# A change to a kernel

A Trainium2 kernel in raw Bass for eight cores. Each change is traced through the code before it is run; then its result is given, and at the end why.

## The inputs

From the reference program:

~~~python
kernel_name = 'mk_decoder_preln_d1_seqx_r8_8889a7'
~~~

The reference program's inputs, by name, type and shape, before any split over the cores:

~~~text
x: float32 [8, 256, 256]
ctx_2048: float32 [8, 1601, 256]
L0_attn_Wq: float32 [256, 2048]
L0_attn_Wk: float32 [256, 512]
L0_attn_Wv: float32 [256, 512]
L0_attn_Wo: float32 [2048, 256]
L0_xattn_q_w: float32 [256, 256]
L0_xattn_q_b: float32 [256]
L0_xattn_k_w: float32 [256, 256]
L0_xattn_k_b: float32 [256]
L0_xattn_v_w: float32 [256, 256]
L0_xattn_v_b: float32 [256]
L0_xattn_k_img_w: float32 [256, 256]
L0_xattn_k_img_b: float32 [256]
L0_xattn_v_img_w: float32 [256, 256]
L0_xattn_v_img_b: float32 [256]
L0_xattn_o_w: float32 [256, 256]
L0_xattn_o_b: float32 [256]
L0_xattn_norm_q_w: float32 [256]
L0_xattn_norm_k_w: float32 [256]
L0_xattn_norm_k_img_w: float32 [256]
L0_ffn_Wr: float32 [256, 8]
L0_ffn_Wg: float32 [8, 256, 256]
L0_ffn_Wu: float32 [8, 256, 256]
L0_ffn_Wd: float32 [8, 256, 256]
~~~

## The kernel

This version passes the check below. Parts that the changes do not touch are left out, as marked.

~~~python
import concourse.bass as bass
from concourse import mybir
from contextlib import ExitStack
F32 = mybir.dt.float32
BF16 = mybir.dt.bfloat16
F32R = mybir.dt.float32r
I32 = mybir.dt.int32
ALU = mybir.AluOpType
ACT = mybir.ActivationFunctionType
X_AXIS = mybir.AxisListType.X
P = 128
CORES, S, D = 8, 256, 256
NT = S // P
FT = D // P
LN_EPS, RMS_EPS = 1e-5, 1e-6
HQ, HKV, HD, WIN = 16, 4, 128, 64
NBLK = S // WIN
NSTEP = NBLK * 2
P_RING = 4
NH, XD = 16, 16
N_TXT, N_IMG = 1344, 257
NKEY = N_TXT + N_IMG
KT_TILES = -(-NKEY // P)
LAST = NKEY - (KT_TILES - 1) * P
MIX = N_TXT // P
HALF = N_TXT - MIX * P
NG = 4
HH = NH // 2
PHASES = [(0, 0), (1, 0), (0, 1), (1, 1)]
NPH = len(PHASES)
XSTEP = NPH * KT_TILES
PARTS = [(0, 0), (1, 0), (2, 0), (0, 1), (1, 1), (0, 2), (1, 2)]
QSLOT = [(0, 3), (3, 5), (5, 7)]
NPART = len(PARTS)
KROWS = XD * NPART
XROWS = KROWS + 2
MAXN = N_TXT // 3
MAX_CHUNKS = [(0, MAXN), (MAXN, MAXN), (2 * MAXN, MAXN), (N_TXT, N_IMG)]
NCHK = len(MAX_CHUNKS)
NO_SCORE = -3e38
XP_RING = 3
KW_RING = 3
CHUNKS = [(0, 2), (2, 4), (4, 6), (6, 8), (8, 10), (10, 11), (11, 13)]
NCH = len(CHUNKS)
NORM_BATCHES = [(0, 6), (6, 13)]
VW = XD + 1
E, F = 8, 256
W_OWN = 4
W_RAW = 2
NEWTON = 3
def kinds_of(t):
    return [(0, 0, P)] if t < MIX else [(0, 0, HALF), (1, HALF, P)] if t == MIX else [(1, 0, key_count(t))]
def chunk_of(t):
    return next((j, t - t0) for j, (t0, t1) in enumerate(CHUNKS) if t0 <= t < t1)
def v_slots(t):
    return (t,) if t < MIX else (MIX, MIX + 1) if t == MIX else (t + 1,)
def key_count(t):
    return LAST if t == KT_TILES - 1 else P
def chunk_keys(j):
    return CHUNKS[j][0] * P, min(CHUNKS[j][1] * P, NKEY)
def key_kinds(j):
    k0, k1 = chunk_keys(j)
    return [(w, max(k0, a), min(k1, b)) for w, a, b in ((0, 0, N_TXT), (1, N_TXT, NKEY)) if max(k0, a) < min(k1, b)]
COPIED = [(0, 2, 3, 5, 6), (3,), (3,), (3,)]
COPIES = [(ph, h) for ph in range(NPH) for h in COPIED[ph]]
def maxima(ph):
    out, behind = [], []
    for h in range(HH):
        units = [("mx", ph, h, c) for c in range(NCHK)]
        out += units[:2] + behind + units[2:]
        behind = [("hm", ph, h)] if h in COPIED[ph] else []
    return out + behind
FRONT = [(("ak", 0), 0), (("ak", 1), 1), (("aq", 0), 1), (("aq", 1), 1), (("ak", 2), 1), (("ak", 3), 2), (("vt", 0), 1), (("vt", 1), 0),
         (("aq", 2), 1), (("aq", 3), 2), (("aq", 4), 1), (("kind",), 0), (("aq", 5), 1), (("aq", 6), 0), (("aq", 7), 0)]
class Context:
    def __init__(self):
        self.made, self.squared = 0, 0
        self.after = [(6, g) for g in ([("kr", 0)], [], [("sc", 0)], [("kt", 0), ("sc", 1), ("ks", 0)],
                                       [("kp", 0), ("kt", 1), ("sc", 2), ("ks", 1)], [("kp", 1), ("kt", 2), ("ks", 2)])]
        self.after += [(13, g) for g in ([("kr", 1), ("kp", 2)], [], [("sc", 3)], [("kt", 3), ("sc", 4)],
                                         [("ks", 3), ("kt", 4), ("sc", 5)], [("ks", 4), ("kt", 5), ("kp", 3), ("sc", 6)],
                                         [("ks", 5), ("kt", 6), ("kp", 4)], [("ks", 6), ("kp", 5)],
                                         [("kp", 6), ("krow",)] + [("kd", g) for g in range(NG)])]
    def product(self):
        t = self.made
        self.made += 1
        j, i = chunk_of(t)
        last = t + 1 == CHUNKS[j][1]
        return [("kv", t)] + self.squares(t) + ([("ct", j + 2)] if last and j + 2 < NCH else [])
    def squares(self, until):
        out = [("sq", t) for t in range(self.squared, until)]
        self.squared = until
        return out
    def next(self):
        if not self.after or self.after[0][0] > self.made:
            return []
        need, group = self.after.pop(0)
        return (self.squares(need) if self.squared < need else []) + group
def schedule():
    context = Context()
    ev = [("ln",), ("ct", 0)] + context.product() + [("xt",), ("ct", 1)]
    for e, keys in FRONT:
        for _ in range(keys):
            ev += context.product()
        ev += [e] + context.next()
    early = maxima(0)
    def some(n):
        return [early.pop(0) for _ in range(min(n, len(early)))]
    behind = {3: [("o", 0, 0), ("o", 0, 1)], 4: [("o", 0, 2), ("o", 0, 3), ("x1", 0)], 5: [("xa", 0), ("xT", 0)], 6: [("q", 0), ("qsq", 0)],
              7: [("qr", 0)]}
    for i in range(-2, NSTEP):
        ev += [("n", i)] if i >= 0 else []
        ev += [("s", i + 2)] if i + 2 < NSTEP else []
        ev += [("v", i - 1)] if i == 4 else []
        ev += [("e", i + 1)] if 0 <= i + 1 < NSTEP else []
        ev += [("t", i)] if i >= 0 else []
        ev += [("v", i - 1)] if i >= 1 and i != 4 else []
        ev += context.next() + behind.get(i, [])
    while context.after:
        ev += context.next()
    ev += [("o", 1, 0), ("o", 1, 1), ("v", NSTEP - 1), ("qx", 0, 0), ("qx", 0, 1)]
    ev += [("o", 1, 2), ("qx", 0, 2), ("qx", 0, 3)] + some(8) + [("o", 1, 3)] + some(4) + [("x1", 1)]
    ev += some(5) + [("warm", 4, 5), ("xa", 1)] + some(2) + [("xT", 1)] + some(2) + [("q", 1), ("qsq", 1)]
    for e in some(len(early)):
        ev += [e] + ([("warm", 4, 1)] if e[0] == "mx" else [])
    ev += [("mred", 0), ("warm", 4, 13), ("mpost", 0), ("warm", 4, 8), ("qr", 1), ("wd", 0), ("wd", 1), ("wrd",), ("xb", 0), ("xb", 1)]
    mid = {s: [] for s in range(XSTEP)}
    end = {s: [] for s in range(XSTEP + 1)}
    for ph in range(1, NPH):
        s0, s1 = max(0, KT_TILES * (ph - 1) - 3), KT_TILES * ph - 3
        units = maxima(ph)
        for i, e in enumerate(units):
            at, part = divmod(i * (s1 - s0) * 3 // len(units), 3)
            (mid if part == 0 else end)[s0 + at].append(e)
        end[s1 - 1] += [("mred", ph)]
        end[s1] += [("mpost", ph)]
    for at, steps in ((2, [("qx", 1, 0), ("qx", 1, 1)]), (4, [("qx", 1, 2), ("qx", 1, 3)])):
        end[at] += steps
    for ph in range(NPH - 1):
        mid[KT_TILES * (ph + 1) + 2] += [("otr", ph)]
    for at, steps in ((30, [("atr", 0)]), (31, [("oproj", 0), ("ln3", 0)]), (34, [("ln3a", 0)]), (35, [("cT", 0)])):
        end[at] += steps
    for e, at in ((0, 9), (1, 17), (2, 25), (3, 33), (4, 40), (5, 45)):
        end[at] += [("ws", e), ("wd", e + W_RAW)]
    end[45] += [("wr",)]
    for s in range(XSTEP):
        ev += [("st", s)] + mid[s]
        if s:
            ev += [("pv", s - 1)]
        if s and s % KT_TILES == 0:
            ev += [("oev", s // KT_TILES - 1)]
        ev += end[s]
    ev += [("pv", XSTEP - 1), ("oev", NPH - 1), ("warm", 0, 3), ("otr", NPH - 1), ("warm", 0, 6), ("atr", 1), ("warm", 0, 2),
           ("oproj", 1), ("warm", 0, 18), ("ln3", 1), ("cT", 1), ("warm", 0, 3)]
    ev += [("gu", 0), ("router",), ("hi", 0), ("gates",)]
    for e in range(1, E - 1):
        ev += [("gu", e)] + ([("dn", e - 1)] if e < E - 2 else []) + [("hi", e)] + ([("ws", e + W_OWN + 1)] if e <= 2 else [])
    ev += [("gu", E - 1), ("dn", E - 3), ("hi", E - 1), ("dn", E - 2)] + [("dl", t) for t in range(NT)]
    return ev
SCHEDULE = schedule()
MISC1 = dict.fromkeys(("ct", "kv", "kt", "xT", "q", "qx", "mx", "mpost"), (6, 7))
MISC3 = dict.fromkeys(("mx", "mpost", "xT", "q", "qx", "otr", "atr", "oproj", "cT"), (4, 5, 7))
BANKS = [MISC1 | dict.fromkeys(("xt", "ak", "aq", "vt", "v"), (4, 5)) | {"s": (0, 1), "t": (2, 3)},
         MISC1 | {"v": (4,), "o": (5,), "s": (0, 1), "t": (2, 3), "mx": (0, 1, 2, 3)},
         MISC3 | {"st": (0, 2), "gu": (0, 2), "router": (7,), "dn": (4, 5), "dl": (5, 0)}]
O_BANK = 6
def bank_uses():
    used, turn, place, stretch, before = [0] * 8, {}, {}, 0, None
    for e in SCHEDULE:
        if e[0] == ("o", "st")[min(stretch, 1)] and stretch < 2:
# ... lines 171 to 181 left out
PLACE, USED_BEFORE = bank_uses()
def decoder_layer(nc, a, out):
    ctx = ExitStack()
    with ctx:
        def sb(name, shape, dt=F32, stack=ctx):
            return stack.enter_context(nc.sbuf_tensor(name, shape, dt))
        def sem(name):
            return ctx.enter_context(nc.semaphore(name))
        X = sb("X", [P, NT, D])
# ... lines 191 to 211 left out
        KS = [m[:, :].bitcast(BF16).rearrange("p (g h n) -> p g h n", g=2, h=4) for m in (ks01_made, ks23_wq)]
        QS = sb("QS", [P, NG, 4, S], BF16)
# ... lines 214 to 221 left out
        q_rstd = sb("q_rstd", [P, NT])
        xmax = sb("xmax", [P, NPH, HH, NCHK])
        mtop = sb("mtop", [P, 2, HH])
        mneg = sb("mneg", [P, 2 * HH])
        mT = sb("mT", [2 * HH, P], BF16)
        junk = sb("junk", [P, D])
        with ExitStack() as sa:
            XT = sb("XT", [P, FT, S], stack=sa)
            xT = XT
            made = ks01_made
            at = [k * FT * 2 * D for k in range(6)]
            xkv_w = [made[:, at[i]:at[i + 1]].rearrange("p (f n) -> p f n", f=FT) for i in range(2)]
            ctxT = made[:, at[2]:at[3]].rearrange("p (r f n) -> p r f n", r=2, f=FT)
            xkv_b = [made[:, at[3] + 2 * D * i:at[3] + 2 * D * (i + 1)] for i in range(2)]
            wk = made[:, at[4]:at[5]].rearrange("p (f n) -> p f n", f=FT)
            XN = made[:, at[5]:at[5] + NT * D].rearrange("p (t n) -> p t n", t=NT)
            maskf = made[:, at[5] + NT * D:at[5] + NT * D + 3 * P].rearrange("p (m n) -> p m n", m=3)
            kp = sb("kp", [P, 3, FT, NKEY], BF16, stack=sa)
            wq = ks23_wq[:, 0:FT * HQ * HD].rearrange("p (f n) -> p f n", f=FT)
            wv_vt = ks23_wq[:, FT * HQ * HD:FT * HQ * HD + FT * HKV * HD + HKV * S]
            wv = wv_vt[:, 0:FT * HKV * HD].rearrange("p (f n) -> p f n", f=FT)
            VT = wv_vt[:, FT * HKV * HD:].rearrange("p (h n) -> p h n", h=HKV)
            kw = wv_vt[:, 0:KW_RING * FT * 2 * P].rearrange("p (r f n) -> p r f n", r=KW_RING, f=FT)
            wo = sb("wo", [P, HQ, D], stack=sa)
            QT = sb("QT", [P, NBLK, HQ, WIN], stack=sa)
            KT = sb("KT", [P, HKV, S], stack=sa)
            V = sb("V", [P, 3, HKV * HD], stack=sa)
            PA = sb("PA", [P, P_RING, 512], stack=sa)
            PT = sb("PT", [P, 2, 512], stack=sa)
            OT = sb("OT", [P, HQ, S], stack=sa)
            mask = sb("mask", [P, 3, 4, P], BF16, stack=sa)
            rowmax = sb("rowmax", [P, P_RING, 4], stack=sa)
            negmax = sb("negmax", [P, P_RING, 4], stack=sa)
            rowsum = sb("rowsum", [P, P_RING, 4], stack=sa)
            rowinv = sb("rowinv", [P, P_RING, 4], stack=sa)
            norm_k = sb("norm_k", [P, 2, FT], stack=sa)
            ctxk = sb("ctxk", [P, KT_TILES, D], stack=sa)
            kindf = OT[0:2, :, :].rearrange("p h n -> p (h n)")[:, 0:NKEY]
            kind = qparts[0:2, :, :, :, :].rearrange("p u h i d -> p (u h i d)")[:, 0:NKEY]
            sumsq = sb("sumsq", [P, KT_TILES], stack=sa)
            k_rstd = sb("k_rstd", [P, KT_TILES], stack=sa)
        with ExitStack() as sc:
            attnT = sb("attnT", [P, FT, S], stack=sc)
            XN3 = sb("XN3", [P, NT, D], stack=sc)
            XT3 = sb("XT3", [P, 2, FT, S], F32R, stack=sc)
            silu = sb("silu", [P, 2, FT * S], stack=sc)
            hf = sb("hf", [P, 2, FT * S], stack=sc)
            hT = sb("hT", [P, 2, 2, FT, S], F32R, stack=sc)
            PX = sb("PX", [P, XP_RING, 2, 512], stack=sc)
            Osb = sb("Osb", [P, 2, S], stack=sc)
            copied = sb("copied", [P, 2, NCHK - 1, MAXN], BF16, stack=sc)
            attn = sb("attn", [P, NT, D], stack=sc)
            oinv = sb("oinv", [P, 2, 2, 4], stack=sc)
            otmp = sb("otmp", [P, 2, 64], stack=sc)
            wr = sb("wr", [P, FT, E], stack=sc)
            wrp = sb("wrp", [P, 2, FT, E], F32R, stack=sc)
            tri = sb("tri", [P, E, E], stack=sc)
            w3 = sb("w3", [P, W_RAW, 3, FT, F], stack=sc)
            w3p = [sb(f"w3p{k}", [P, 2, 3, FT, F], F32R, stack=sc) for k in range(W_OWN)] + w3p
            logit = sb("logit", [P, NT, E], stack=sc)
            prob = sb("prob", [P, NT, E], stack=sc)
            beats = sb("beats", [P, NT, E, E], stack=sc)
            ties = sb("ties", [P, NT, E, E], stack=sc)
            rank = sb("rank", [P, NT, E], stack=sc)
            gate = sb("gate", [P, NT, E], stack=sc)
            top = sb("top", [P, NT], stack=sc)
            topsum = sb("topsum", [P, NT], stack=sc)
        psum = ctx.enter_context(nc.psum_tensor("psum", [P, 8, 512], F32))
        bank = [psum[:, b, :] for b in range(8)]
        bank_full = [sem(f"bank_full{b}") for b in range(8)]
        bank_free = [sem(f"bank_free{b}") for b in range(8)]
        chain, pool_chain = sem("chain"), sem("pool_chain")
        load_x, load_ident, load_mask = sem("load_x"), sem("load_ident"), sem("load_mask")
        load_k, load_v, load_o = sem("load_k"), sem("load_v"), sem("load_o")
        load_q = [sem(f"load_q{q}") for q in range(4)]
        load_kind, load_norm, load_xq, load_xo = sem("load_kind"), sem("load_norm"), sem("load_xq"), sem("load_xo")
        load_xkv = [sem("load_xkv_txt"), sem("load_xkv_img")]
        load_kvb = [sem("load_kvb_txt"), sem("load_kvb_img")]
        exp_first = sem("exp_first")
        ctx_loaded = [sem(f"ctx_loaded{i}") for i in range(4)]
        const_ready = sem("const_ready")
        sums_cleared = sem("sums_cleared")
        v_init = sem("v_init")
        kind_cast, kind_rows = sem("kind_cast"), sem("kind_rows")
        xn_ready = sem("xn_ready")
        a_negmax, a_norm = sem("a_negmax"), sem("a_norm")
        sq_done, k_root, k_scaled = sem("sq_done"), sem("k_root"), sem("k_scaled")
        k_first, k_second, k_split = sem("k_first"), sem("k_second"), sem("k_split")
        ks_loaded = [sem(f"ks_loaded{g}") for g in range(NG)]
        b_xn, x_biased = sem("b_xn"), sem("x_biased")
        b_stats, b_root, q_root = sem("b_stats"), sem("b_root"), sem("q_root")
        qsq_done, q_parts, q_copied = sem("qsq_done"), sem("q_parts"), sem("q_copied")
        copied_part, copied_max = sem("copied_part"), sem("copied_max")
        mneg_ready, m_rows = sem("mneg_ready"), sem("m_rows")
        pv_done, o_evac, o_scaled = sem("pv_done"), sem("o_evac"), sem("o_scaled")
        c_stats, c_root = sem("c_stats"), sem("c_root")
        load_w = [sem(f"load_w{i}") for i in range(W_RAW)]
        load_r, wr_split = sem("load_r"), sem("wr_split")
        w_hi, w_late, w_lo = sem("w_hi"), sem("w_late"), sem("w_lo")
        c_xn, c_xhi, c_shift, c_exp = sem("c_xn"), sem("c_xhi"), sem("c_shift"), sem("c_exp")
        c_silu, c_hhi, c_hlo = sem("c_silu"), sem("c_hhi"), sem("c_hlo")
        stored = sem("stored")
        block = ctx.enter_context(nc.Block())
        def wait_full(eng, *e):
            b, n = PLACE[e]
            eng.wait_ge(bank_full[b], n + 1)
        def wait_read(eng, *e):
            b, n = PLACE[e]
            eng.wait_ge(bank_free[b], n + 1)
        def wait_all_read(eng, steps):
            last = {}
            for e in steps:
                b, n = PLACE[e]
                last[b] = max(last.get(b, 0), n + 1)
            for b, n in sorted(last.items()):
                eng.wait_ge(bank_free[b], n)
        def link_on(eng, semaphore):
            count = [0]
            def link(ins):
                count[0] += 1
                ins.then_inc(semaphore, 1)
                eng.wait_ge(semaphore, count[0])
            return link
        @block.sync
        def _(sp):
            def load_heads(w, n, h0, h1, done):
                sp.dma_start(w[:, :, h0 * HD:h1 * HD],
                             a[n][:, h0 * HD:h1 * HD].rearrange("(f p) n -> p f n", p=P)).then_inc(done, 16)
            def wt(name):
                return a[name].rearrange("(f p) n -> p f n", p=P)
            c_ = a["ctx"]
            def load_text(t0, t1, done):
                sp.dma_start(ctxk[:, t0:t1, :], c_[N_IMG + t0 * P:N_IMG + t1 * P, :].rearrange("(t p) d -> p t d", p=P)).then_inc(done, 16)
            def load_kv(i, s):
                sp.dma_start(xkv_w[i][:, :, 0:D], wt(f"wT_k{s}")).then_inc(load_xkv[i], 16)
                sp.dma_start(xkv_w[i][:, :, D:2 * D], wt(f"wT_v{s}")).then_inc(load_xkv[i], 16)
            def load_kv_bias(i, s):
                sp.dma_start(xkv_b[i][:, 0:D], a[f"L0_xattn_k{s}_b"].partition_broadcast(P)).then_inc(load_kvb[i], 16)
                sp.dma_start(xkv_b[i][:, D:2 * D], a[f"L0_xattn_v{s}_b"].partition_broadcast(P)).then_inc(load_kvb[i], 16)
# ... lines 361 to 391 left out
            for e in SCHEDULE:
# ... lines 393 to 401 left out
                elif kind_ == "kd":
                    g = arg[0]
                    half, r = divmod(g, 2)
                    for i, (pk, _) in enumerate(PARTS):
                        sp.dma_start(KS[half][XD * i:XD * (i + 1), r, :, :], kp[64 * r:64 * r + 64, pk, half, :]).then_inc(ks_loaded[g], 16)
                elif kind_ == "mpost":
                    wait_read(sp, *e)
                    half, qt = PHASES[arg[0]]
                    sp.dma_start(QS[KROWS:XROWS, 2 * half:2 * half + 2, :, qt * P:(qt + 1) * P].rearrange("p g h n -> p (g h) n"),
                                 mT[:, :]).then_inc(m_rows, 16)
                elif kind_ == "wrd":
                    sp.dma_start(wr[:, :, :], a["L0_ffn_Wr"].rearrange("(f p) n -> p f n", p=P)).then_inc(load_r, 16)
                    sp.dma_start(tri[:, :, :], a["c_tri"]).then_inc(load_r, 16)
                elif kind_ == "wd":
                    ex = arg[0]
                    if ex == 0:
                        wait_read(sp, "o", NT - 1)
                        for g in range(NG):
                            sp.wait_ge(ks_loaded[g], 16 * NPART)
                    if ex >= W_RAW:
                        sp.wait_ge(w_lo, ex - W_RAW + 1)
                    for j, n in enumerate(("L0_ffn_Wg", "L0_ffn_Wu", "L0_ffn_Wd")):
                        sp.dma_start(w3[:, ex % W_RAW, j, :, :], a[n][ex].rearrange("(f p) n -> p f n", p=P)).then_inc(load_w[ex % W_RAW], 16)
            for t in range(NT):
                wait_read(sp, "dl", t)
# ... lines 427 to 429 left out
        def _(pe):
            def product(dst, stationary, moving, first, last):
                for k, (s_, m_) in enumerate(((0, 0), (0, 1), (1, 0))):
                    mm = pe.matmul(dst, stationary(s_), moving(m_), start=first and k == 0, stop=last and k == 2)
                return mm
            def project(dst, w, head):
                for f in range(FT):
                    mm = pe.matmul(dst, w[:, f, head * HD:(head + 1) * HD], XT[:, f, :], start=(f == 0), stop=(f == FT - 1))
                return mm
            pe.wait_ge(load_ident, 16)
            OBv = bank[O_BANK].rearrange("p (k q) -> p k q", k=2)
            for e in SCHEDULE:
                kind_, arg = e[0], e[1:]
                e = e[:2] if kind_ == "o" else e
                if e in PLACE:
# ... lines 445 to 447 left out
                    dst, done = bank[b], bank_full[b]
                if kind_ == "warm":
                    b, n = arg
                    if b == 4:
# ... lines 452 to 577 left out
                elif kind_ == "mx":
# ... lines 579 to 585 left out
                    pe.matmul(dst[:, 0:kn], QS[0:KROWS, g, h % 4, qt * P:(qt + 1) * P], KS[half][0:KROWS, h // 4, h % 4, k0:k0 + kn],
                              start=True, stop=True).then_inc(done, 1)
                elif kind_ == "mpost":
                    pe.wait_ge(mneg_ready, arg[0] + 1)
                    pe.transpose(dst[0:2 * HH, 0:P], mneg[:, :], ident[:, :]).then_inc(done, 1)
# ... lines 591 to 605 left out
                elif kind_ == "pv":
# ... lines 607 to 616 left out
                    for v in v_slots(t):
                        for h in range(HH):
                            gg, r = divmod(h, 4)
                            mm = pe.matmul(OBv[32 * r:32 * r + VW, v // (MIX + 1), gg * P:(gg + 1) * P], Vc[0:kn, v, HH * half + h, :],
                                           PX[0:kn, s % XP_RING, gg, r * P:(r + 1) * P],
                                           start=(v == 0 and gg == 0), stop=(v == KT_TILES and gg == 1), skip_group_check=True,
                                           tile_position=(0, 32 * r))
# ... lines 624 to 684 left out
        def _(act):
# ... lines 686 to 688 left out
            for e in SCHEDULE:
# ... lines 690 to 694 left out
                if kind_ == "xt":
                    wait_full(act, *e)
                    act.activation(XT[:, :, :], src_f, ACT.Copy).then_inc(done, 1)
                elif kind_ == "kind":
                    act.wait_ge(load_kind, 16)
                    act.activation(kind, kindf, ACT.Copy).then_inc(kind_cast, 1)
                elif kind_ == "aq":
                    k = arg[0]
                    wait_full(act, *e)
                    act.activation(QT[:, :, 2 * k:2 * k + 2, :].rearrange("p b h q -> p h b q"),
                                   src.rearrange("p (h b q) -> p h b q", h=2, b=NBLK), ACT.Copy).then_inc(done, 1)
                elif kind_ == "e":
                    i = arg[0]
# ... lines 708 to 712 left out
                    for q in range(4):
                        ins = act.activation(PA[:, i % P_RING, q * P:(q + 1) * P], src[:, q * P:(q + 1) * P], ACT.Exp,
                                             bias=negmax[:, i % P_RING, q:q + 1], scale=1.0 / HD,
                                             accum_out=rowsum[:, i % P_RING, q:q + 1])
                    ins.then_inc(done, 1)
                elif kind_ == "t":
                    i = arg[0]
                    wait_full(act, *e)
                    if i >= 2:
                        wait_full(act, "v", i - 2)
                    act.activation(PT[:, i % 2, :], src, ACT.Copy).then_inc(done, 1)
                elif kind_ == "ct":
                    k0, k1 = chunk_keys(arg[0])
                    wait_full(act, *e)
                    act.activation(ctxT[:, arg[0] % 2, :, 0:k1 - k0], src_f[:, :, 0:k1 - k0], ACT.Copy).then_inc(done, 1)
                elif kind_ == "sq":
                    t = arg[0]
                    kn = key_count(t)
                    wait_read(act, "kv", t)
                    if t:
                        act.wait_ge(sq_done, t)
                    act.activation(junk[0:kn, :], ctxk[0:kn, t, :], ACT.Square, accum_out=sumsq[0:kn, t:t + 1]).then_inc(sq_done, 1)
                elif kind_ == "kt":
                    j = arg[0]
                    k0, k1 = chunk_keys(j)
                    wait_full(act, *e)
                    if j == 0:
                        act.wait_ge(load_norm, 64)
                    for w, s0, s1 in key_kinds(j):
                        for f in range(FT):
                            part = src_f[:, f, s0 - k0:s1 - k0]
                            ins = act.activation(kp[:, 0, f, s0:s1], part, ACT.Copy, scale=norm_k[:, w, f:f + 1])
                    ins.then_inc(k_first, 1)
                elif kind_ == "kp":
                    j = arg[0]
                    k0, k1 = chunk_keys(j)
                    wait_read(act, "kt", j)
                    act.activation(kp[:, 1, :, k0:k1], kw[:, j % KW_RING, :, 0:k1 - k0], ACT.Copy).then_inc(k_second, 1)
                elif kind_ == "xT":
                    u = arg[0]
                    wait_full(act, *e)
                    act.activation(xT[:, :, u * P:(u + 1) * P], src[:, 0:D].rearrange("p (f n) -> p f n", f=FT), ACT.Copy).then_inc(done, 1)
                elif kind_ == "qsq":
                    u = arg[0]
                    wait_read(act, "q", u)
                    if u == 0:
                        act.wait_ge(sq_done, KT_TILES)
                    else:
                        act.wait_ge(qsq_done, u)
                    act.activation(junk[:, :], qraw[:, u, :], ACT.Square, accum_out=sumsq_q[:, u:u + 1]).then_inc(qsq_done, 1)
                elif kind_ == "qr":
                    u = arg[0]
                    for i, (s0, s1) in enumerate(QSLOT):
                        act.wait_ge(q_parts, 3 * u + i + 1)
                        act.activation(qparts[:, u, :, s0 + 1:s1, :],
                                       qparts[:, u, :, s0:s0 + 1, :].to_broadcast([P, NH, s1 - s0 - 1, XD]), ACT.Copy).then_inc(q_copied, 1)
                elif kind_ == "qx":
                    u, g = arg
                    wait_full(act, *e)
                    act.activation(QS[0:KROWS, g, :, u * P:(u + 1) * P], src[0:KROWS, :].rearrange("p (h n) -> p h n", h=4),
                                   ACT.Copy).then_inc(done, 1)
                elif kind_ == "mx" and arg[:2] in COPIES and arg[2] < NCHK - 1:
                    i = COPIES.index(arg[:2])
                    wait_full(act, *e)
                    if i >= 2:
                        act.wait_ge(copied_max, i - 1)
                    act.activation(copied[:, i % 2, arg[2], :], src[:, 0:MAXN], ACT.Copy).then_inc(done, 1)
                elif kind_ == "st":
                    s = arg[0]
                    kn = key_count(s % KT_TILES)
                    wait_full(act, *e)
                    if s >= XP_RING:
                        act.wait_ge(pv_done, s - XP_RING + 1)
                    act.activation(PX[0:kn, s % XP_RING, :, :], psum[0:kn, b:b + 2, :], ACT.Exp, scale=float(XD) ** -0.5).then_inc(done, 1)
                elif kind_ == "oev":
                    g = arg[0]
                    act.wait_ge(pv_done, KT_TILES * (g + 1))
                    if g:
                        wait_full(act, "otr", g - 1)
                    act.activation(Osb[:, :, :], bank[O_BANK].rearrange("p (k q) -> p k q", k=2), ACT.Copy).then_inc(o_evac, 1)
                elif kind_ == "atr":
                    wait_full(act, *e)
                    act.activation(attnT[:, :, arg[0] * P:(arg[0] + 1) * P], src[:, 0:D].rearrange("p (f n) -> p f n", f=FT), ACT.Copy).then_inc(done, 1)
                elif kind_ == "wr":
                    act.wait_ge(load_r, 32)
                    act.activation(wrp[:, 0, :, :], wr[:, :, :], ACT.Copy).then_inc(wr_split, 1)
                elif kind_ == "ws" and arg[0] >= W_OWN + 2:
                    ex = arg[0]
                    act.wait_ge(load_w[ex % W_RAW], 48 * (ex // W_RAW + 1))
                    wait_full(act, "st", XSTEP - 1)
                    act.activation(w3p[ex][:, 0, :, :, :], w3[:, ex % W_RAW, :, :, :], ACT.Copy).then_inc(w_late, 1)
                elif kind_ == "cT":
                    wait_full(act, *e)
                    act.activation(XT3[:, 0, :, arg[0] * P:(arg[0] + 1) * P], src[:, 0:D].rearrange("p (f n) -> p f n", f=FT), ACT.Copy).then_inc(c_xhi, 1)
                elif kind_ == "router":
                    act.wait_ge(c_shift, 1)
                    act.activation(prob[:, :, :], logit[:, :, :], ACT.Exp).then_inc(c_exp, 1)
                elif kind_ == "gu":
                    ex = arg[0]
                    wait_full(act, *e)
                    act.activation(silu[:, ex % 2, :], bank[b], ACT.Silu).then_inc(c_silu, 1)
                elif kind_ == "hi":
                    ex = arg[0]
                    wait_read(act, "gu", ex)
                    if ex >= 2:
                        wait_full(act, "dn", ex - 2)
                    act.activation(hT[:, ex % 2, 0, :, :], hf[:, ex % 2, :].rearrange("p (m n) -> p m n", m=FT), ACT.Copy).then_inc(c_hhi, 1)
        @block.vector
        def _(dve):
            link = link_on(dve, chain)
            def inverse_root(src, scale, eps, n, result):
# ... lines 824 to 839 left out
            def layer_norm(tiles, dst):
                t0, t1 = tiles[0], tiles[-1] + 1
                for t in tiles:
                    ins = dve.bn_stats(stats[:, t, :], X[:, t, :])
                link(ins)
                for t in tiles:
                    ins = dve.bn_aggr(meanvar[:, t, :], stats[:, t, :])
                link(ins)
                inverse_root(meanvar[:, t0:t1, 1], 1.0, LN_EPS, len(tiles), rstd[:, t0:t1])
                for t in tiles:
                    ins = dve.tensor_scalar(dst[:, t, :], X[:, t, :], meanvar[:, t, 0:1], rstd[:, t:t + 1], ALU.subtract, ALU.mult)
                return ins
            dve.memset(xmax[:, :, :, :], NO_SCORE).then_inc(sums_cleared, 1)
            dve.memset(sumsq[:, :], 1.0).then_inc(sums_cleared, 1)
            dve.wait_ge(sums_cleared, 2)
            for e in SCHEDULE:
# ... lines 856 to 873 left out
                elif kind_ == "s":
                    r = arg[0] % P_RING
                    wait_full(dve, *e)
                    link(dve.tensor_reduce(rowmax[:, r, :], src.rearrange("p (q k) -> p q k", q=4), X_AXIS, ALU.max))
                    dve.tensor_scalar(negmax[:, r, :], rowmax[:, r, :], -1.0 / HD, None, ALU.mult).then_inc(a_negmax, 1)
                elif kind_ == "n":
# ... lines 880 to 922 left out
                    if j >= KW_RING:
                        dve.wait_ge(k_split, j - KW_RING + 1)
                    for w, s0, s1 in key_kinds(j):
                        for f in range(FT):
                            ins = dve.scalar_tensor_tensor(out=kw[:, j % KW_RING, f, s0 - k0:s1 - k0], in0=src_f[:, f, s0 - k0:s1 - k0],
                                                           scalar=norm_k[:, w, f:f + 1], in1=kp[:, 0, f, s0:s1], op0=ALU.mult, op1=ALU.subtract)
                    ins.then_inc(done, 1)
                elif kind_ == "x1":
                    u = arg[0]
                    wait_read(dve, "o", u)
                    link(dve.bn_stats(stats[:, u, :], X[:, u, :]))
                    dve.bn_aggr(meanvar[:, u, :], stats[:, u, :]).then_inc(b_stats, 1)
                elif kind_ == "xa":
                    u = arg[0]
                    dve.wait_ge(b_root, u + 1)
                    dve.tensor_scalar(xn[:, u, :], X[:, u, :], meanvar[:, u, 0:1], rstd[:, u:u + 1], ALU.subtract, ALU.mult).then_inc(b_xn, 1)
                elif kind_ == "q":
                    u = arg[0]
                    wait_full(dve, *e)
                    dve.tensor_tensor(qraw[:, u, :], src[:, 0:D], xq_b[:, :], ALU.add).then_inc(done, 1)
                elif kind_ == "qr":
                    u = arg[0]
                    if u == 0:
                        dve.wait_ge(kind_rows, 32)
                    dve.wait_ge(q_root, u + 1)
                    part = [qparts[:, u, :, s0, :] for s0, _ in QSLOT]
                    raw = qraw[:, u, :].rearrange("p (h d) -> p h d", d=XD)
                    res = qres[:, u, :].rearrange("p (h d) -> p h d", d=XD)
                    link(dve.scalar_tensor_tensor(out=qraw[:, u, :], in0=qraw[:, u, :], scalar=q_rstd[:, u:u + 1], in1=norm_q[:, :],
                                                  op0=ALU.mult, op1=ALU.mult))
                    dve.tensor_copy(part[0], raw).then_inc(q_parts, 1)
                    dve.wait_ge(q_parts, 3 * u + 1)
                    link(dve.tensor_tensor(res, raw, part[0], ALU.subtract))
                    dve.tensor_copy(part[1], res).then_inc(q_parts, 1)
                    dve.wait_ge(q_parts, 3 * u + 2)
                    dve.tensor_tensor(part[2], res, part[1], ALU.subtract).then_inc(q_parts, 1)
                elif kind_ == "mx":
                    ph, h, c = arg
                    if (ph, h) in COPIES and c < NCHK - 1:
                        continue
                    wait_full(dve, *e)
                    dve.tensor_reduce(xmax[:, ph, h, c:c + 1], src[:, 0:MAX_CHUNKS[c][1]], X_AXIS, ALU.max).then_inc(done, 1)
                elif kind_ == "hm":
                    wait_all_read(dve, [("mx",) + arg + (c,) for c in range(NCHK - 1)])
                    text = copied[:, COPIES.index(arg) % 2, :, :].rearrange("p c n -> p (c n)")
                    dve.tensor_scalar(text, text, NO_SCORE, NO_SCORE, ALU.max, ALU.max, accum_out=xmax[:, arg[0], arg[1], 0:1]).then_inc(copied_max, 1)
                elif kind_ == "mred":
                    ph = arg[0]
                    copies = sum(p <= ph for p, _ in COPIES)
                    dve.wait_ge(copied_max, copies)
                    wait_all_read(dve, [u for u in maxima(ph) if u[0] == "mx"])
                    dve.tensor_reduce(mtop[:, 0, :], xmax[:, ph, :, 0:NCHK - 1], X_AXIS, ALU.max)
                    link(dve.tensor_copy(mtop[:, 1, :], xmax[:, ph, :, NCHK - 1]))
                    dve.tensor_scalar(mneg[:, :], mtop[:, :, :].rearrange("p k h -> p (k h)"), -1.0, None, ALU.mult).then_inc(mneg_ready, 1)
                elif kind_ == "mpost":
                    ph = arg[0]
                    wait_full(dve, *e)
                    if ph:
                        dve.wait_ge(m_rows, 16 * ph)
                    dve.tensor_copy(mT[:, :], src[0:2 * HH, 0:P]).then_inc(done, 1)
                elif kind_ == "otr":
                    half, qt = PHASES[arg[0]]
                    wait_full(dve, *e)
                    ov = src.rearrange("p (k g h d) -> p k g h d", k=2, g=2, h=4)
                    link(dve.reciprocal(oinv[:, :, :, :], ov[:, :, :, :, XD]))
                    scaled = [otmp.rearrange("p g (h d) -> p g h d", h=4), ov[:, 1, :, :, 0:XD]]
                    for kd in range(2):
                        ins = dve.tensor_tensor(scaled[kd], ov[:, kd, :, :, 0:XD], oinv[:, kd, :, :].unsqueeze(3).to_broadcast([P, 2, 4, XD]), ALU.mult)
                    ins.then_inc(o_scaled, 1)
                    dve.wait_ge(o_scaled, arg[0] + 1)
                    dve.tensor_tensor(attn[:, qt, P * half:P * (half + 1)].rearrange("p (g h d) -> p g h d", g=2, h=4), scaled[1], scaled[0],
                                      ALU.add).then_inc(done, 1)
                elif kind_ == "oproj":
                    u = arg[0]
                    wait_full(dve, *e)
                    dve.wait_ge(x_biased, u + 1)
                    dve.tensor_tensor(X[:, u, :], X[:, u, :], src[:, 0:D], ALU.add).then_inc(done, 1)
                elif kind_ == "ln3":
                    u = arg[0]
                    wait_read(dve, "oproj", u)
                    if u:
                        layer_norm([u], XN3).then_inc(c_xn, 1)
                    else:
                        link(dve.bn_stats(stats[:, u, :], X[:, u, :]))
                        dve.bn_aggr(meanvar[:, u, :], stats[:, u, :]).then_inc(c_stats, 1)
                elif kind_ == "ln3a":
                    u = arg[0]
                    dve.wait_ge(c_root, 1)
                    dve.tensor_scalar(XN3[:, u, :], X[:, u, :], meanvar[:, u, 0:1], rstd[:, u:u + 1], ALU.subtract, ALU.mult).then_inc(c_xn, 1)
                elif kind_ == "cT":
# ... lines 1013 to 1016 left out
                elif kind_ == "router":
                    wait_full(dve, *e)
                    lv = src[:, 0:NT * E].rearrange("p (t e) -> p t e", e=E)
                    link(dve.tensor_reduce(top[:, :], lv, X_AXIS, ALU.max))
                    dve.tensor_tensor(logit[:, :, :], lv, top[:, :].unsqueeze(2).to_broadcast([P, NT, E]), ALU.subtract).then_inc(c_shift, 1)
                elif kind_ == "gates":
# ... lines 1023 to 1029 left out
                    link(dve.tensor_tensor(beats[:, :, :, :], beats[:, :, :, :], ties[:, :, :, :], ALU.add))
                    link(dve.tensor_reduce(rank[:, :, :], beats[:, :, :, :], X_AXIS, ALU.add))
                    link(dve.scalar_tensor_tensor(out=gate[:, :, :], in0=rank[:, :, :], scalar=1.5, in1=prob[:, :, :],
                                                  op0=ALU.is_lt, op1=ALU.mult))
                    link(dve.tensor_reduce(topsum[:, :], gate[:, :, :], X_AXIS, ALU.add))
                    link(dve.reciprocal(top[:, :], topsum[:, :]))
                    link(dve.tensor_tensor(gate[:, :, :], gate[:, :, :], top[:, :].unsqueeze(2).to_broadcast([P, NT, E]), ALU.mult))
                elif kind_ == "gu":
                    ex = arg[0]
                    dve.wait_ge(c_silu, ex + 1)
                    if ex >= 2:
                        dve.wait_ge(c_hlo, ex - 1)
                    dve.tensor_tensor(hf[:, ex % 2, :], silu[:, ex % 2, :], bank[b + 1], ALU.mult).then_inc(done, 1)
                elif kind_ == "hi":
                    ex = arg[0]
                    dve.wait_ge(c_hhi, ex + 1)
                    dve.tensor_tensor(hT[:, ex % 2, 1, :, :], hf[:, ex % 2, :].rearrange("p (m n) -> p m n", m=FT),
                                      hT[:, ex % 2, 0, :, :].bitcast(F32), ALU.subtract).then_inc(c_hlo, 1)
                elif kind_ == "dn":
# ... lines 1049 to 1063 left out
        def _(pool):
            link = link_on(pool, pool_chain)
            def inverse_root(src, scale, eps, y):
                n = y.shape[1]
                v, t = (k[:, 0:n] for k in pool_newton)
                link(pool.tensor_scalar(v, src, scale, eps, ALU.mult, ALU.add))
                link(pool.tensor_tensor(y, v, minus_half[:, 0:n], ALU.pow))
                link(pool.tensor_tensor(t, y, y, ALU.mult))
                link(pool.tensor_tensor(t, t, v, ALU.mult))
                link(pool.tensor_scalar(t, t, -0.5, 1.5, ALU.mult, ALU.add))
                return pool.tensor_tensor(y, y, t, ALU.mult)
# ... lines 1075 to 1086 left out
            for e in SCHEDULE:
# ... lines 1088 to 1100 left out
                elif kind_ == "kp":
# ... lines 1102 to 1104 left out
                    pool.tensor_tensor(kp[:, 2, :, k0:k1], kw[:, j % KW_RING, :, 0:k1 - k0], kp[:, 1, :, k0:k1], ALU.subtract).then_inc(k_split, 1)
                elif kind_ == "xb":
                    u = arg[0]
                    pool.wait_ge(b_xn, u + 1)
# ... lines 1109 to 1116 left out
                elif kind_ == "ws":
                    ex = arg[0]
                    if ex < W_OWN + 2:
                        pool.wait_ge(load_w[ex % W_RAW], 48 * (ex // W_RAW + 1))
                        if ex >= W_OWN:
                            wait_full(pool, "st", KT_TILES * (NPH - 1) - 1)
                        pool.tensor_copy(w3p[ex][:, 0, :, :, :], w3[:, ex % W_RAW, :, :, :]).then_inc(w_hi, 1)
                        pool.wait_ge(w_hi, ex + 1)
                    else:
                        pool.wait_ge(w_late, ex - W_OWN - 1)
                    for j in range(3):
                        for f in (range(FT) if ex >= W_OWN + 2 else [slice(0, FT)]):
                            ins = pool.tensor_tensor(w3p[ex][:, 1, j, f, :], w3[:, ex % W_RAW, j, f, :],
                                                     w3p[ex][:, 0, j, f, :].bitcast(F32), ALU.subtract)
                    ins.then_inc(w_lo, 1)
def kernel(**inputs):
# ... lines 1133 to 1135 left out
    def constants():
        r = _np.arange(P)[:, None] % WIN
        k = _np.arange(P)[None, :]
        own = (k < WIN) & (k <= r)
        std = (k >= r + 1) & (k <= r + WIN)
        swap = ((k < WIN) & (k <= r)) | ((k >= WIN) & (k - WIN >= r + 1))
        mask = _np.stack([_np.where(m, 0.0, -1e30) for m in (own, std, swap)], 1).astype(_np.float32)
        tri = _np.broadcast_to(_np.tril(_np.ones((E, E), _np.float32), -1), (P, E, E))
        kinds = _np.zeros((2, NKEY), _np.float32)
        kinds[0, :N_TXT] = 1.0
        kinds[1, N_TXT:] = 1.0
        return {"c_ident": _np.eye(P, dtype=_np.float32), "c_mask": mask, "c_tri": _np.ascontiguousarray(tri), "c_kind": kinds}
    data = {n: _np.asarray(v) for n, v in inputs.items()}
# ... lines 1149 to 1158 left out
        core = dict(shared, x=_np.ascontiguousarray(x[c]), ctx=_np.ascontiguousarray(context[c]))
        in_maps.append({f"in_{n}": v for n, v in core.items()})
    nc = _bacc.Bacc("TRN2", target_bir_lowering=False, num_devices=1)
    aps = {n[3:]: nc.dram_tensor(n, v.shape, mybir.dt.from_np(v.dtype), kind="ExternalInput").ap() for n, v in in_maps[0].items()}
    out = nc.dram_tensor("out_x", (S, D), F32, kind="ExternalOutput").ap()
# ... lines 1164 to 1167 left out
~~~

## The check

Each version is built for the chip and then run in the instruction-level simulator with its race detector on. The run must end, and the outputs must be finite and agree with the reference within bounds. A version can fail by a data race, a semaphore race, a deadlock, NaN or inf, wrong values, a read of memory that it has not written, or a refusal by the build. The simulator fills memory that was never written with NaN and refuses most reads of bytes that still belong to an earlier tile. The race detector takes semaphore waits and drains, with what follows from them, as order. Queue order serves between TensorE's matmuls and transposes, except in the row-tile case below; on another engine it does not order a compute instruction's write after an earlier compute instruction's read, whatever the distance. It also counts as data races, when nothing orders them, two engines on one PSUM bank and 32-partition quadrant, reads included; two matmuls from different row tiles of one tiling mode into one bank and quadrant; and two Pool instructions in which different Q7 cores both read or both write the same 16 partitions, the cores being counted from each operand's start partition. A wait on an engine's compute instruction covers its earlier compute instructions. Most reads of SBUF or PSUM bytes last written under another tensor's name are refused, padding included.

## Change 1, to the kernel above

~~~diff
--- before.py
+++ after.py
@@ -61,7 +61,9 @@
 def key_kinds(j):
     k0, k1 = chunk_keys(j)
     return [(w, max(k0, a), min(k1, b)) for w, a, b in ((0, 0, N_TXT), (1, N_TXT, NKEY)) if max(k0, a) < min(k1, b)]
-COPIED = [(0, 2, 3, 5, 6), (3,), (3,), (3,)]
+COPIED = [(0, 2, 3, 4, 6, 7), (2, 5), (2, 5), (2, 5)]
+C_RING = 3
+FOLDS = 3
 COPIES = [(ph, h) for ph in range(NPH) for h in COPIED[ph]]
 def maxima(ph):
     out, behind = [], []
@@ -123,7 +125,7 @@
     ev += some(5) + [("warm", 4, 5), ("xa", 1)] + some(2) + [("xT", 1)] + some(2) + [("q", 1), ("qsq", 1)]
     for e in some(len(early)):
         ev += [e] + ([("warm", 4, 1)] if e[0] == "mx" else [])
-    ev += [("mred", 0), ("warm", 4, 13), ("mpost", 0), ("warm", 4, 8), ("qr", 1), ("wd", 0), ("wd", 1), ("wrd",), ("xb", 0), ("xb", 1)]
+    ev += [("mred", 0), ("warm", 4, 10), ("mpost", 0), ("warm", 4, 8), ("qr", 1), ("wd", 0), ("wd", 1), ("wrd",), ("xb", 0), ("xb", 1)]
     mid = {s: [] for s in range(XSTEP)}
     end = {s: [] for s in range(XSTEP + 1)}
     for ph in range(1, NPH):
@@ -264,12 +266,11 @@
             attnT = sb("attnT", [P, FT, S], stack=sc)
             XN3 = sb("XN3", [P, NT, D], stack=sc)
             XT3 = sb("XT3", [P, 2, FT, S], F32R, stack=sc)
-            silu = sb("silu", [P, 2, FT * S], stack=sc)
-            hf = sb("hf", [P, 2, FT * S], stack=sc)
             hT = sb("hT", [P, 2, 2, FT, S], F32R, stack=sc)
             PX = sb("PX", [P, XP_RING, 2, 512], stack=sc)
+            silu, hf = PX[:, 0, :, :], PX[:, 1, :, :]
             Osb = sb("Osb", [P, 2, S], stack=sc)
-            copied = sb("copied", [P, 2, NCHK - 1, MAXN], BF16, stack=sc)
+            copied = sb("copied", [P, C_RING, NCHK - 1, MAXN], BF16, stack=sc)
             attn = sb("attn", [P, NT, D], stack=sc)
             oinv = sb("oinv", [P, 2, 2, 4], stack=sc)
             otmp = sb("otmp", [P, 2, 64], stack=sc)
@@ -311,7 +312,7 @@
         b_xn, x_biased = sem("b_xn"), sem("x_biased")
         b_stats, b_root, q_root = sem("b_stats"), sem("b_root"), sem("q_root")
         qsq_done, q_parts, q_copied = sem("qsq_done"), sem("q_parts"), sem("q_copied")
-        copied_part, copied_max = sem("copied_part"), sem("copied_max")
+        copied_max = sem("copied_max")
         mneg_ready, m_rows = sem("mneg_ready"), sem("m_rows")
         pv_done, o_evac, o_scaled = sem("pv_done"), sem("o_evac"), sem("o_scaled")
         c_stats, c_root = sem("c_stats"), sem("c_root")
@@ -774,9 +775,9 @@
                 elif kind_ == "mx" and arg[:2] in COPIES and arg[2] < NCHK - 1:
                     i = COPIES.index(arg[:2])
                     wait_full(act, *e)
-                    if i >= 2:
-                        act.wait_ge(copied_max, i - 1)
-                    act.activation(copied[:, i % 2, arg[2], :], src[:, 0:MAXN], ACT.Copy).then_inc(done, 1)
+                    if i >= C_RING:
+                        act.wait_ge(copied_max, i - C_RING + 1)
+                    act.activation(copied[:, i % C_RING, arg[2], :], src[:, 0:MAXN], ACT.Copy).then_inc(done, 1)
                 elif kind_ == "st":
                     s = arg[0]
                     kn = key_count(s % KT_TILES)
@@ -964,8 +965,11 @@
                     dve.tensor_reduce(xmax[:, ph, h, c:c + 1], src[:, 0:MAX_CHUNKS[c][1]], X_AXIS, ALU.max).then_inc(done, 1)
                 elif kind_ == "hm":
                     wait_all_read(dve, [("mx",) + arg + (c,) for c in range(NCHK - 1)])
-                    text = copied[:, COPIES.index(arg) % 2, :, :].rearrange("p c n -> p (c n)")
-                    dve.tensor_scalar(text, text, NO_SCORE, NO_SCORE, ALU.max, ALU.max, accum_out=xmax[:, arg[0], arg[1], 0:1]).then_inc(copied_max, 1)
+                    text = copied[:, COPIES.index(arg) % C_RING, :, :].rearrange("p c n -> p (c n)")
+                    for k in range(1, FOLDS + 1):
+                        n = N_TXT >> k
+                        link(dve.tensor_tensor(text[:, 0:n], text[:, 0:n], text[:, n:2 * n], ALU.max))
+                    dve.tensor_reduce(xmax[:, arg[0], arg[1], 0:1], text[:, 0:n], X_AXIS, ALU.max).then_inc(copied_max, 1)
                 elif kind_ == "mred":
                     ph = arg[0]
                     copies = sum(p <= ph for p, _ in COPIES)
~~~

### Trace

1. Hunks, in order.
 - `COPIED` becomes six heads in phase 0 and two in each later phase; `C_RING = 3` and `FOLDS = 3` are new.
 - One warm count goes from 13 to 10.
 - `silu` and `hf` stop being tensors and become `PX[:, 0, :, :]` and `PX[:, 1, :, :]`. `copied` gets three slots. Every `sc` tensor after `XT3` moves.
 - `copied_part` is removed.
 - ACT's copy of a maximum uses `i % C_RING` and waits `copied_max >= i - C_RING + 1`.
 - `hm` becomes three halving `tensor_tensor` max steps plus a `tensor_reduce`.

2. Do the folds compute the maximum? `text` is [128, 1344] bf16. k=1 gives n=672 (0:672 against 672:1344), k=2 gives 336, k=3 gives 168, and all halve exactly. The reduce covers 0:168 into fp32 `xmax[..., 0:1]`. Chunks 1 and 2 of that head keep `NO_SCORE` from the memset, and `mred` takes the max over them. Each fold passes through `link`, which increments `chain` and waits, so read-after-write and write-after-read are ordered. Both inputs start at partition 0, in SBUF. The values match the old form.

3. Ring of three. COPIES in phase 0 has h=0,2,3,4,6,7 as i=0..5. i=3 (h=4) waits `copied_max >= 1`, which is hm 0, emitted within h=1. i=4 (h=6) waits 2, hm of h=2, emitted within h=3. i=5 (h=7) waits 3, hm of h=3, emitted within h=4. Phase 1: i=6 (h=2) waits 4. Last, i=11 waits 9. All these `hm` events precede the copy in SCHEDULE, so no cycle forms. The increment is on the final reduce and its wait covers the folds before it. `mred` waits 6, 8, 10, 12, which equals the `hm` count up to each phase.

4. Bank traffic. `hm` takes no bank. More `mx` units are read by ACT in place of DVE. PE's reuse of a bank follows `bank_free`, with the detail in the partly left-out `bank_uses` and PE preamble. The branch in DVE skips exactly the heads ACT takes (`(ph, h) in COPIES and c < NCHK - 1`), so each unit has one reader.

5. Aliases `silu` and `hf`. Each is [128, 2, 512] fp32, the old shape. The last users of PX: s=51 in slot 0, s=49 in slot 1. ACT's `oev` 3 waits `pv_done >= 52` before ACT reaches `gu` 0, so `silu` does not overwrite live probabilities. DVE writes `hf` after `c_silu >= ex + 1`, an increment issued by ACT after that same wait. PE's reads are closed by `act.wait_ge(pv_done, KT_TILES * (g + 1))`.

6. Overlay. `sa` closes before `sc` opens, so both start at one base. Bytes per partition in `sa`, relative: XT 0..2048; kp 3·2·1601·2 = 19212, 2048..21260; wo 16384, about 21280..37664; QT ..54048; KT ..58144; V ..64288; PA ..72480; PT ..76576; OT ..92960.
 `sc` before: attnT, XN3, XT3 end at 8192; silu and hf to 16384; hT to 24576; PX 24576..36864; Osb to 38912; copied 38912..44288, inside QT.
 `sc` now: hT 8192..16384; PX 16384..28672; Osb 28672..30720; copied 30720..38784; attn to 40832; w3 from 41856.
 So `copied` now lies on wo, and `PX` now reaches into kp.

7. Does `copied` overwrite wo before its last read? Slot 0 is 30720..33408, wo offset 9440..12128, at 1024 bytes a head: heads 9 to 11. Head 12 starts at about 33568. `some(8)` emits h0 c0..c3, h1 c0, c1, hm 0, h1 c2, so only slot 0 is written before ("o",1,3). If ("o",1,k) takes heads 4k..4k+3 (the PE lines are left out), heads 8 to 11 are read by ("o",1,2), before mx h0 on PE, and ACT's `wait_full` covers those matmuls, which complete in order. Slot 1, 33408..36096, belongs to h=2, emitted in `some(4)` after ("o",1,3). ACT's wait on that unit covers the last wo read. On that assignment the place is ordered, with about 160 bytes to spare on slot 0.

8. Does `PX` overwrite kp before its last read? kp is read by the `kd` DMAs: `kp[64 * r:64 * r + 64, pk, half, :]`. For pk=2, half=1 the bytes are 2048 + 5·3202 = 18058 up to 21260. PX slot 0 is 16384..20480 and slot 1 is 20480..24576. So st 0 and st 1 write bytes that kd for g=2 and g=3 read, on all partitions. Before the change PX began at 24576, clear of kp.

9. What orders ACT's st 0 write after those two DMAs? ACT waits only `wait_full(act, *e)` for s < 3, so the order must come through PE. Phase 0 is half 0: its `mx` and `st` read `KS[0]`, filled by g=0 and g=1. Half 1 is first read by phase 1's `mx`, placed from `mid[0]` on, after ("st", 0) in SCHEDULE. The printed wait for all four `ks_loaded` is in SP's `wd` 0, and its result reaches others through `load_w`, first used by Pool's `ws` 0 at s=9. The `m_rows` DMA is issued on SP before that wait, and DMAs on one queue do not complete in order; the Trainium skill's DMA page says only the completion semaphore gives that. Nothing printed orders the g=2,3 reads with the PX write.

10. Could a left-out PE line wait for all four semaphores earlier? The PE lines of `mx` and `st` are partly left out. There is one semaphore per g, and phase 0 needs only two of them. This stays open, and no printed line closes it.

11. Other shifted tensors. hT (8192..16384) over kp is written at `hi`, after phase 1's maxima have needed g=2,3. w3 at 41856..54144 lies on QT and a little of KT, loaded after `wait_read(sp, "o", 1)`. attn is on QT, dead by then. Total size falls by 5504 bytes, so space is no concern.

12. Weighing. The folds, ring and aliases close. The riskiest access is PX slots 0 and 1 on kp's last part, read by the kd DMAs of heads 8 to 15. On the printed lines no wait joins them, and a detector that counts waits would report it however early the DMA ends. The forecast is a data race at st 0 or st 1. The remaining doubt is an unprinted PE wait.

Verdict before the run: it fails with a data race (chance of passing: 42 in 100).

### Result

The version failed with a data race.

~~~text
RaceCondition: Single-core race (core 0)
WRITE(PX) without proper synchronization with prior op READ(kp) that updates ks_loaded2 to 48, but this WRITE only waited on ks_loaded2 >= 0. The prior op is SDMA packets on HWDGE queue of SP (qSPDynamicHW) engines 0,1,2,3,4,5,6,7,8,9,10,11,12,13,14,15 (#53 on engine 0).
Prior Instruction I-111 :  SP DMACopy out=[dt.bfloat16@ks23_wq_set+409856:[[12808, 16], [1601, 4], [1, 1601]]] in=[dt.bfloat16@kp_set+8005:[[9606, 64], [1, 1], [1, 1601]]] queue=qSPDynamicHW mode=Copy oob_is_err=True cce_op=AluOpType.bypass single_packet=False ant_dge_precooked=False  update:S[ks_loaded2]+=16
Current Instruction I-2654 : ACT Activation wait:S[bank_full0]>=13 out=[dt.float32@PX_set:[[3072, 128], [1, 1024]]] in=[dt.float32@psum_set:[[4096, 128], [1, 1024]], 0, 0.25, 0] func=ActivationFunctionType.Exp  update:S[bank_free0]++1
~~~

## Trying a fix

Steps 8 and 9 found this. Offset 8005 is 5·1601, so I-111 is the `kd` DMA with g=2, pk=2, half=1; I-2654 is `st` 0. ACT lacks the `ks_loaded` wait. One wait there covers slot 1 and g=3, which has the same slip.

~~~diff
--- before.py
+++ after.py
@@ -783,4 +783,7 @@
                     kn = key_count(s % KT_TILES)
                     wait_full(act, *e)
+                    if s == 0:
+                        for g in range(NG):
+                            act.wait_ge(ks_loaded[g], 16 * NPART)
                     if s >= XP_RING:
                         act.wait_ge(pv_done, s - XP_RING + 1)
~~~

Each `kd` group issues seven DMAs of 16, so 16 * NPART is its full count and every read of kp has ended before ACT writes PX slot 0; program order after the wait covers slot 1 and the later hT. SP issues all the groups without needing `st` 0, so no cycle forms. The remaining risk is a second overlay fault hidden behind this one, perhaps on wo or in the PX aliases, but the printed orders close those. Chance of passing: 85 in 100.

The patched version passed the check.

The pass confirms the missing wait. The patch cures the fault; the version was not run on a chip. ACT gives up any overlap of `st` 0 with unfinished `kd` reads; `silu`, `hf`, the ring and the folds stay. By reading, the same waits in PE before the matmuls of `st` 0 would also serve, through `bank_full` (not run). No run tested the g=0 and g=1 waits alone. "the printed orders close those" is too strong: the `wo` reads stand in left-out PE lines.

## Why change 1 failed

The deciding rule is the Trainium skill's: a DMA's full completion count shows that it has finished, and here nothing else ordered ACT's write after the `kd` reads of g=2 and g=3. Before the change `silu` and `hf`, as tensors of their own, kept `PX` at 24576, above the end of `kp` at 21260, so ACT needed no wait on these DMAs. A chip has no other order either, so a late DMA could load bytes of `PX`'s exponentials as key parts (not run).

The trace in hindsight. The forecast was right, by the right cause; steps 8 and 9 decided it.

Steps 6 and 7 missed that slot 2 of `copied`, 36096..38784, lies on `wo`'s heads 14 and 15 and then on QT, so `copied` is not on `wo` alone and step 7 checked only slots 0 and 1. Step 10's doubt, an unprinted PE wait, is settled: no wait on g=2 had reached the write. Steps 4, 7 and 11 lean on left-out lines. The failing run reached `st` 0 with no report on step 7's `copied` on `wo`. The patched version keeps that placement and passes, so the check found it ordered.

To carry over. When a tensor is removed or aliased in one of two stacks that share a base, recompute every later offset. For each tensor that lands on new bytes, find what orders its first writes after the earlier accesses there, DMA reads included.
